# A change to a kernel

A Trainium2 kernel in raw Bass. Each change is traced through the code before it is run; then its result is given, and at the end why.

## The inputs

From the reference program:

~~~python
kernel_name = 'mk_adaln_d2_jaxref_r8_20d611'
~~~

The reference program's inputs, by name, type and shape:

~~~text
L0_attn_x: float32 [8, 256, 256]
L0_attn_Wq: float32 [256, 256]
L0_attn_Wk: float32 [256, 64]
L0_attn_Wv: float32 [256, 64]
L0_attn_Wo: float32 [256, 256]
L0_ffn_W1: float32 [1024, 256]
L0_ffn_W2: float32 [256, 1024]
L0_ffn_W3: float32 [1024, 256]
L0_c: float32 [8, 256]
L0_wmod: float32 [256, 1536]
L1_attn_Wq: float32 [256, 2048]
L1_attn_bq: float32 [2048]
L1_attn_Wk: float32 [256, 128]
L1_attn_bk: float32 [128]
L1_attn_Wv: float32 [256, 128]
L1_attn_bv: float32 [128]
L1_attn_Wo: float32 [2048, 256]
L1_attn_bo: float32 [256]
L1_ffn_gate_w: float32 [16, 256]
L1_ffn_w13: float32 [16, 352, 256]
L1_ffn_w2: float32 [16, 256, 176]
L1_ffn_sw13: float32 [704, 256]
L1_ffn_sw2: float32 [256, 352]
L1_c: float32 [8, 256]
L1_wmod: float32 [256, 1536]
~~~

## The kernel

This version passes the check below. Parts that the changes do not touch are left out, as marked.

~~~python
from contextlib import ExitStack
import concourse.bass as bass
from concourse import mybir
import numpy as np
F32 = mybir.dt.float32
F32R = mybir.dt.float32r
BF16 = mybir.dt.bfloat16
I32 = mybir.dt.int32
ALU = mybir.AluOpType
ACT = mybir.ActivationFunctionType
AX = mybir.AxisListType
P = 128
NB = 8
T = 256
D = 256
KC = D // P
# ... lines 17 to 21 left out
HT = HID // P
EXP = 16
TOPK = 6
INNER = 176
SHARED = 2 * INNER
HALVES = 2 * EXP
SHH = 4
CHAIN_AT = 4
LATE_AT = 10
# ... lines 31 to 41 stand in the diff
C_IDX, C_W = D, D + 1
ROW = 288
XROWS = EXP * REGION + P
AROWS = NTOK + P
HEADS1 = 16
SC0 = DH ** -0.5
# ... lines 48 to 53 left out
F_LT = F_ROW + NT
# ... lines 55 to 91 left out
def route_constants():
# ... lines 93 to 100 left out
    f[:, F_ROW:F_ROW + NT] = np.arange(NT)
    f[:, F_LT:F_LT + EXP * EXP] = (e[None, :] <= e[:, None]).astype(np.float32).reshape(-1)
# ... lines 103 to 111 left out
def wait(eng, sem, b, per, n):
    v = b * per + n
    if v > 0:
        eng.wait_ge(sem, v)
class Order:
    def __init__(self, sem):
        self.sem, self.n = sem, 0
    def __call__(self, eng, ins):
        self.n += 1
        ins.then_inc(self.sem, 1)
        eng.wait_ge(self.sem, self.n)
# ... lines 123 to 126 left out
def h_bank(q):
    return 6 if q < NSH or q % 2 else 3
def y_bank(u):
    return 7 if u < NTT or u % 2 else 4
# ... lines 131 to 137 left out
def adaln_two_layers(nc, x, consts, routeb, routef, padrows, cT, wmod, wq, wk, wv, wo, w13, w2, wk1, wv1, bcol1, wo1,
                     bo1, gate, moe, gate_rows, hs, xs, acc, out):
    ctx = ExitStack()
    with ctx:
# ... lines 142 to 146 left out
        IDT = sb("ident", [P, P])
# ... lines 148 to 150 left out
        ident = IDT[:, :]
# ... lines 152 to 180 left out
        with nc.sbuf_tensor("tile_onehot", [P, NT, EXP], BF16) as OH, nc.sbuf_tensor("tile_y", [P, 4, D], F32) as YS, \
                nc.sbuf_tensor("tile_index", [P, NT], I32) as IX:
            OHT = YS[:, :, :].rearrange("p a d -> p (a d)").bitcast(BF16)[:, 0:NT * EXP].rearrange(
# ... lines 184 to 188 left out
        HB = [sb(f"hid{i}", [P, T]) for i in range(3)]
        HH = [sb(f"hid_high{i}", [P, T], F32R) for i in range(3)]
        HL = [sb(f"hid_low{i}", [P, T], F32R) for i in range(3)]
# ... lines 192 to 204 left out
        ACCR = aliased("acc_rows", [P, NB, SUMS, TT * D])
        WALL = aliased("moe_weights", [P, HALVES, 2, WCOLS], F32R)
        RAWS = [(0, SHH), (SHH, LATE_AT), (10, 14), (14, 18), (18, 24), (24, 32)]
        with ExitStack() as over:
            RAW = [over.enter_context(nc.sbuf_tensor(f"moe_raw{lo}", [P, hi - lo, 2, WCOLS], F32)) for lo, hi in RAWS]
        def raw_half(n):
# ... lines 211 to 216 stand in the diff
                return over.enter_context(nc.sbuf_tensor(name, shape, dt))
            XN2 = s1("xn_1", [P, TT, D])
            HT2 = s1("hT_1", [P, KC, T])
            L1B = s1("attn1", [P, 3, T])
            HR = s1("token_rows", [P, 2, TT, ROW])
            GB2 = s1("gate_b_1", [P, D])
# ... lines 223 to 227 left out
        SETUP = layer0.enter_context(nc.sbuf_tensor("setup_area", [P, 10 * 2 * WCOLS], F32))
# ... lines 229 to 273 left out
        WKEEP = sb("moe_all", [P, HALVES, 2, WCOLS], F32R)
# ... lines 275 to 278 left out
        CC = RFL[:, F_LT - F_ROW:F_LT - F_ROW + NT]
        PS = ctx.enter_context(nc.psum_tensor("psum", [P, 8, 512], F32))
# ... lines 281 to 289 left out
        B_Q, B_K, B_V = (ring[0], OP), GUP[0], ring[3]
# ... lines 291 to 295 left out
        BK = [PS[:, i, :] for i in range(8)]
        B_H2 = B_RT = BK[3]
        RANK = B_RT[:, 2 * EXP:4 * EXP]
        COUNT = B_RT[:, 4 * EXP:5 * EXP]
        def bank1(what, b):
            return BK[3] if b < NB - 2 else BK[{"xnT": 0, "kv": 1, "v": 1, "scores": 0, "probsT": 1, "ctx": 0, "wo": 1}[what]]
# ... lines 302 to 319 left out
        (cs_ready, mod_ps, mod_sb, modT_ps, modc_ready, gr_ready, w2_ps, w2_ping, w2_done, w2_split, w13_split,
         wo1_done, wo1_ps, consts_ready, late_high, early_done) = (sem(n) for n in (
            "cond_ready", "mod_in_psum", "mod_in_sbuf", "modT_in_psum", "mod_cols_ready", "gate_rows_ready",
            "w2_in_psum", "w2_evacuated", "w2_ready", "w2_split", "w13_split", "wo1_ready", "wo1_in_psum", "consts_ready",
            "late_high", "early_done"))
        late_low = sem("late_low")
# ... lines 326 to 328 left out
            return {n: sem(f"{n}_{layer}{which}") for n in some}
        L = [dict(attn=names(0, "a"), ffn=names(0, "f")), dict(attn=names(1, "a"), ffn=names(1, "f"))]
        G0 = NB * HT
        s = {n: sem(n) for n in (
            "q_ps", "k_ps", "v_ps", "rope_done", "qk_rot", "qk_high", "qk_split", "v_done", "kst_ps", "kst_done", "qst_ps",
            "qst_act", "s_ps", "max_done", "nm_split", "nmT_ps", "nmT_done",
# ... lines 335 to 341 stand in the diff
            "lg_ps", "lmax", "lexp", "row_ps", "row_done", "row_set", "selected", "rank_ps", "placed",
            "tail_dve")}
        rows_in = [sem(f"rows_in{c}") for c in range(2)]
        dve_steps, pool_steps = sem("dve_steps"), sem("pool_steps")
        def xtile(b, tt):
            return XA[:, b * TT + tt, :]
# ... lines 348 to 356 left out
        PE0_MAX = {0: [("gu", 1)], 1: [("gu", 2)], 2: [("down", 0), ("gu", 3)], 3: [("down", 1)], 4: [("gu", 4)]}
        PE0_CTX = {0: [("down", 2)], 1: [("gu", 5)], 2: [("down", 3)], 3: [("down", 4)], 4: [("gu", 6)]}
# ... lines 359 to 386 left out
        def _(sp):
# ... lines 388 to 422 left out
            def turn0(ia, jf, nxt):
# ... lines 424 to 427 left out
                if ia == 1:
# ... lines 429 to 431 left out
                    sp.dma_start(RAW[0][:, :, 1, :], moe[:, HALVES:HALVES + SHH, :]).then_inc(ld_early, 16)
# ... lines 433 to 464 left out
            for u in range(3, NTT):
# ... lines 466 to 471 left out
                sp.wait_ge(s["y1_done"], y + 1)
                sp.dma_start(acc[0][y * P:(y + 1) * P, :], YB[y % 2][:, :]).then_inc(sh_stored[y % 2], 16)
            sp.wait_ge(s["tab_ready"], 1)
            def load_tile(i):
# ... lines 476 to 483 left out
                sp.dma_start(XT[:, u % 4, :], xs[bass.ds(row, P), :]).then_inc(ld_tile[u % 4], 16)
            for i in range(4):
                load_tile(i)
                if i < 3:
                    y = NTT - 3 + i
                    sp.wait_ge(s["y1_done"], y + 1)
# ... lines 490 to 493 left out
            for i in range(4, NT):
                load_tile(i)
            for h in range(SUMS):
                sp.wait_ge(added[h], 16 * len(range(h, NT, SUMS)))
# ... lines 498 to 506 left out
        def _(po):
            order = Order(pool_steps)
            order(po, po.memset(HALF[:, :], -0.5))
            def norm(layer, which, b):
# ... lines 511 to 513 left out
                wait(po, m["mv"], b, 1, 1)
                wait(po, m["xn"], b, 1, 0)
                order(po, po.tensor_scalar(ve[:, :], mv[:, :, 1], EPS, None, ALU.add))
                po.tensor_tensor(rs[:, :], ve[:, :], HALF[:, :], ALU.pow).then_inc(m["rstd"], 1)
            def low_tile(j, b, per, high, low):
                i, _ = slot(j, per)
                wait(po, s[high], b, per, j + 1)
                po.tensor_tensor(HL[i][:, :], HB[i][:, :], HH[i][:, :].bitcast(F32), ALU.subtract)\
                    .then_inc(s[low], 1)
            def setup_splits():
                po.wait_ge(w2_split, 1)
                po.tensor_tensor(W2LO[:, :, :], W2F[:, :, :], W2HI[:, :, :].bitcast(F32), ALU.subtract)\
                    .then_inc(w2_split, 1)
                po.wait_ge(w13_split, 1)
                po.tensor_tensor(W13L[:, :, :, :], W13RAW[:, :, :, :], W13H[:, :, :, :].bitcast(F32), ALU.subtract)\
                    .then_inc(w13_split, 1)
            def early(n):
                po.wait_ge(ld_early, 16)
# ... lines 532 to 538 stand in the diff
                po.wait_ge(s["row_done"], b + 1)
                po.wait_ge(s["row_set"], b + 1)
                if b == 0:
                    po.wait_ge(rows_ready, 16 * (NB + 2 * SUMS))
                for tt in range(TT):
                    po.indirect_dma_start(xs[:, :], bass.IndirectOffsetOnAxis(ap=IDX[par][:, tt, k:k + 1], axis=0),
                                          HR[:, par, tt, :], None).then_inc(sent[par], 16)
            def turn0(ia, jf, nxt):
                c1, c2 = chains(ia)
                last = c2 - 1 if c2 else None
                def tile(j):
                    if jf is not None:
                        low_tile(j, jf, HT, "high", "low")
# ... lines 552 to 557 left out
                for j in range(3):
                    tile(j)
                    if last is not None:
                        send(last, 3 + j)
                if 2 <= ia < 2 + SHH:
                    early(ia - 2)
                tile(3)
                def causal(g, part, count):
                    pr = PR[g % 4][:, 0:4 * T].rearrange("p (r t) -> p r t", r=REP)[:, :, 0:P] if part == 0 else \
                        PR[g % 4][:, 4 * T:6 * T].rearrange("p (r t) -> p r t", r=REP)
                    wait(po, s["exp_done"], ia, 2 * KV, count)
                    po.affine_select(out=pr, in_=pr, compare_op=ALU.is_ge, fill=0.0, base=0,
# ... lines 570 to 591 left out
            for i in range(3 * HT):
                if i % 3 == 2:
                    low_tile(i // 3, NB - 1, HT, "high", "low")
# ... lines 595 to 608 left out
            for i in range(NT):
                u = NTT + i
                po.wait_ge(s["weighted"], i + 1)
                po.wait_ge(s["y1_done"], u + 1)
                if i == 0:
                    for par in range(2):
                        po.wait_ge(sh_stored[par], 16 * NTT // 2)
                if i >= SUMS:
                    po.wait_ge(added[i % SUMS], 16 * (i // SUMS))
# ... lines 618 to 620 left out
        def _(act):
# ... lines 622 to 634 left out
            nc.scalar.activation(W2PING.rearrange("p a d -> p (a d)"), PS[:, 4:8, :].rearrange("p b n -> p (b n)"),
                                 ACT.Copy, scale=1.0 / 64).then_inc(w2_ping, 1)
            def high_weights():
# ... lines 638 to 640 left out
                nc.scalar.activation(SELK[:, :, :, :], SELQK[:, S_K - S_Q:S_ALL - S_Q].rearrange("p (c h n) -> p c h n", c=2, h=2),
                                     ACT.Copy).then_inc(act_setup, 1)
                act.wait_ge(w2_done, 1)
                nc.scalar.activation(W2HI[:, :, :], W2F[:, :, :], ACT.Copy).then_inc(w2_split, 1)
            def split_hT(layer, b):
                m = L[layer]["ffn"]
                wait(act, m["hT"], b, 1, 1)
                nc.scalar.activation(HFH[:, :, :], HTT[1][:, :, :], ACT.Copy).then_inc(m["hT_split"], 1)
            def tanh0(b, j):
                wait(act, s["gu_ps"], b, HT, j + 1)
                i, before = slot(j, HT)
                wait(act, s["low"], b, HT, before + 1)
                nc.scalar.activation(HB[i][:, :], GUP[j % 2][:, 0:T], ACT.Tanh, scale=0.5).then_inc(s["tanh"], 1)
            def high_tile(j, b, per, hid, used, high):
                wait(act, s[hid], b, per, j + 1)
                i, before = slot(j, per)
                wait(act, s[used], b, per, before + 1)
                nc.scalar.activation(HH[i][:, :], HB[i][:, :], ACT.Copy).then_inc(s[high], 1)
# ... lines 659 to 671 left out
            def high_qk(b, c):
                rows = P if c < 2 else 64
                wait(act, s["qk_rot"], b, 3, {2: 1, 0: 2, 1: 3}[c])
                nc.scalar.activation(QH[0:rows, c, :], QR[0:rows, c, :], ACT.Copy).then_inc(s["qk_high"], 1)
            def start0(b):
                high_qk(b, 2)
                wait(act, s["v_ps"], b, 1, 1)
                nc.scalar.activation(VA[:, :, :, 0:DH], B_V[:, 0:2 * 64].rearrange("p (t g d) -> p t g d", t=TT, g=KV),
                                     ACT.Copy).then_inc(s["v_done"], 1)
            def chain(what, b):
# ... lines 682 to 690 left out
                if what == "v":
                    wait(act, s["v1T_ps"], b, 1, 1)
                    nc.scalar.activation(V1.rearrange("p i d -> p (i d)"), bank1("v", b)[:, 0:T], ACT.Copy).then_inc(s["v1_done"], 1)
# ... lines 694 to 702 left out
                if what == "ctx":
                    wait(act, s["o1_ps"], b, 1, 1)
                    nc.scalar.activation(OT1, bank1("ctx", b)[:, 0:T], ACT.Copy).then_inc(s["o1_done"], 1)
# ... lines 706 to 717 left out
            def turn0(ia, jf, nxt):
# ... lines 719 to 728 left out
                        high_tile(j, jf, HT, "hid", "down_used", "high")
                def evac_qst(m):
                    wait(act, s["qst_ps"], b, 4, m + 1)
                    half = slice(0, 2) if m % 2 == 0 else slice(2, 4)
                    nc.scalar.activation(QST[:, m // 2, half, :].rearrange("p r t -> p (r t)"), B_QST[m],
                                         ACT.Copy).then_inc(s["qst_act"], 1)
                def evac_nmT(c):
                    wait(act, s["nmT_ps"], b, 2, c + 1)
                    wait(act, rows_in[c], b, 32, 0)
                    nc.scalar.activation(NMT[:, c, :], B_NMT[0:32, 0:T], ACT.Copy).then_inc(s["nmT_done"], 1)
# ... lines 739 to 750 left out
                if b == 0:
                    act.wait_ge(ld_w13, 16)
                    nc.scalar.activation(W13H[:, :, :, :], W13RAW[:, :, :, :], ACT.Copy).then_inc(w13_split, 1)
# ... lines 754 to 769 left out
                for g in range(KV):
# ... lines 771 to 774 left out
                    lo = 0 if g % 2 == 0 else 4 * T
                    nc.scalar.activation(PRP[pair % 2][:, :, lo:lo + 512], SPA.rearrange("p (n c) -> p n c", n=2), ACT.Exp,
# ... lines 777 to 793 left out
                nc.scalar.activation(CXT.rearrange("p k t -> p (k t)"), B_CTXT, ACT.Copy)\
                    .then_inc(s["ctxT_done"], 1)
                if b == 0:
                    act.wait_ge(wo1_ps, 1)
                    nc.scalar.activation(WO1[:, :], FO[:, 0:D], ACT.Copy).then_inc(wo1_done, 1)
# ... lines 799 to 803 left out
            act.wait_ge(consts_ready, 1)
            start0(0)
            layer0_turns(turn0)
            def tile_tanh(q):
                act.wait_ge(s["gu_ps"], G0 + q + 1)
                if q >= 3:
# ... lines 810 to 820 stand in the diff
                act.wait_ge(s["down_used"], G0 + q + 1)
                if u < NTT:
                    if u >= 2:
                        act.wait_ge(sh_stored[u % 2], 16 * (u // 2))
                    to = YB[u % 2][:, :]
                else:
# ... lines 827 to 830 left out
                nc.scalar.activation(to, BK[y_bank(u)][:, 0:D], ACT.Copy).then_inc(s["y1_done"], 1)
            def x_high(u):
                act.wait_ge(s["xT_ps"], u + 1)
                if u >= 2:
                    used = 2 * (u - 2) + 1 if u - 2 < NTT else u - 2 - NTT + NSH
                    act.wait_ge(s["gu_ps"], G0 + used + 1)
                nc.scalar.activation(HFH[:, u % 2, :], BK[a_bank(u)][:, 0:D], ACT.Copy).then_inc(s["x_high"], 1)
            def high_half(n):
                nc.scalar.activation(WALL[:, n, 0, :], raw_half(n), ACT.Copy).then_inc(late_high, 1)
# ... lines 840 to 842 left out
            for i in range(3 * HT):
# ... lines 844 to 846 left out
                if i % 3 == 2:
                    high_tile(j, NB - 1, HT, "hid", "down_used", "high")
# ... lines 849 to 851 left out
            for n, (lo, hi) in enumerate(LOTS):
                act.dma_start(RAW[2 + n][:, :, 1, :], moe[:, lo:hi, :]).then_inc(ld_late[n], 16)
            for q in range(-2, NSH + NT + 1):
                if q + 2 < NSH and q % 2 == 0:
                    x_high((q + 2) // 2)
                if NSH <= q + 2 < NSH + NT:
                    x_high(tile_of(q + 2))
                if 0 <= q + 1 < NSH + NT:
                    tile_tanh(q + 1)
                if 0 <= q < NSH + NT:
# ... lines 862 to 867 stand in the diff
                if n is not None:
                    lot = max(i for i, (lo, _) in enumerate(LOTS) if lo <= n)
                    act.wait_ge(ld_late[lot], 16)
                    high_half(n)
                if q == NSH + 1:
                    act.wait_ge(s["low"], G0 + NSH)
                    act.wait_ge(s["down_used"], G0 + NSH)
# ... lines 875 to 877 left out
                    for n in (1, 0):
                        lo, hi = RAWS[n]
                        act.dma_start(RAW[n][:, :, 1, :], moe[:, lo:hi, :]).then_inc(ld_last, 16)
                if q - NSH in LAST_AT:
                    act.wait_ge(ld_last, 32)
                    high_half(LATE_AT - 1 - LAST_AT.index(q - NSH))
        @block.vector
        def _(dve):
# ... lines 886 to 889 left out
            step(dve.scalar_tensor_tensor(CS[:, :, :, :].rearrange("p l k b -> p (l k b)"),
                                          CS[:, :, :, :].rearrange("p l k b -> p (l k b)"), 1.0,
                                          CT[:, :, :, :].rearrange("p l k b -> p (l k b)"), ALU.add, ALU.mult))
            dve.tensor_scalar(CS[:, :, :, :], CS[:, :, :, :], 0.5, None, ALU.mult).then_inc(cs_ready, 1)
# ... lines 894 to 906 left out
            def norm(layer, which, b, to):
# ... lines 908 to 914 left out
                for tt in range(TT):
                    ins = dve.tensor_scalar(to[:, tt, :], xtile(b, tt), MV[layer][side][:, tt, 0:1],
                                            RS[layer][side][:, tt:tt + 1], ALU.subtract, ALU.mult)
                ins.then_inc(m["xn"], 1)
            def low_hT(layer, b):
                m = L[layer]["ffn"]
                wait(dve, m["hT_split"], b, 2, 1)
                dve.tensor_tensor(HFL[:, :, :], HTT[1][:, :, :], HFH[:, :, :].bitcast(F32), ALU.subtract)\
                    .then_inc(m["hT_split"], 1)
            def residual(b):
# ... lines 925 to 929 left out
                dve.tensor_tensor(Y, B_WO.rearrange("p (t d) -> p t d", t=TT), g, ALU.mult).then_inc(s["wo_read"], 1)
                wait(dve, s["wo_read"], b, 1, 1)
                dve.tensor_tensor(xboth(b), xboth(b), Y, ALU.add).then_inc(m["x_done"], 1)
            def ffn_residual(layer, b, Y, used, per, read, half):
                m = L[layer]["ffn"]
                if half != 1:
                    wait(dve, s[used], b, per, per)
                    wait(dve, m["gate_in"], b, 16, 16)
                    dve.tensor_tensor(Y, FO.rearrange("p (t d) -> p t d", t=TT),
                                      spread(GB_[1][:, :].rearrange("p (a d) -> p a d", a=1), 1, TT), ALU.mult)\
# ... lines 940 to 957 left out
            def gates(l):
# ... lines 959 to 965 left out
                dve.tensor_tensor(GR[:, :, :], GR[:, :, :], GT[:, :, :], ALU.mult).then_inc(gr_ready, 1)
# ... lines 967 to 987 left out
            def rotate(b, c):
                rows, n = (P if c < 2 else 64), {2: 1, 0: 2, 1: 3}[c]
                ps = (B_Q[c] if c < 2 else B_K)[0:rows, :]
# ... lines 991 to 996 left out
                dve.tensor_tensor(RT[0:rows, 1, :], ps[:, T:2 * T], sinT[0:rows, :], ALU.mult).then_inc(s["rope_done"], 1)
                wait(dve, s["rope_done"], b, 3, n)
                dve.tensor_tensor(QR[0:rows, c, :], RT[0:rows, 0, :], RT[0:rows, 1, :], ALU.add).then_inc(s["qk_rot"], 1)
            def low_qk(b, c):
                rows = P if c < 2 else 64
                wait(dve, s["qk_high"], b, 3, {2: 1, 0: 2, 1: 3}[c])
                dve.tensor_tensor(QL[0:rows, c, :], QR[0:rows, c, :], QH[0:rows, c, :].bitcast(F32),
                                  ALU.subtract).then_inc(s["qk_split"], 1)
# ... lines 1005 to 1007 left out
            def hidden0(b, j):
                wait(dve, s["tanh"], b, HT, j + 1)
                hid = HB[slot(j, HT)[0]][:, :]
                order(dve, dve.scalar_tensor_tensor(hid, hid, 1.0, GUP[j % 2][:, 0:T], ALU.add, ALU.mult))
                dve.tensor_tensor(hid, hid, GUP[j % 2][:, T:2 * T], ALU.mult).then_inc(s["hid"], 1)
            def residual0(b, half=None):
                ffn_residual(0, b, RT[:, :, :], "down_used", HT, "ffn0_read", half)
            def turn0(ia, jf, nxt):
# ... lines 1016 to 1079 left out
                def contexts(n):
# ... lines 1081 to 1085 left out
                    for g in range(4):
                        ins = dve.tensor_tensor(
                            CX[:, tt, (4 * q + g) * 32:(4 * q + g + 1) * 32].rearrange("p (r d) -> p r d", r=REP),
                            v[:, g, :, 0:DH],
                            spread(rd[:, g, :].rearrange("p (r o) -> p r o", o=1), 2, DH), ALU.mult)
# ... lines 1091 to 1126 left out
            def gated(q):
                hid, bank = HB[q % 3][:, 0:INNER], BK[g_bank(q)]
                dve.wait_ge(s["tanh"], G0 + q + 1)
                dve.scalar_tensor_tensor(hid, hid, 1.0, bank[:, 0:INNER], ALU.add, ALU.mult).then_inc(s["act1"], 1)
                dve.wait_ge(s["act1"], q + 1)
                if q < NSH:
                    dve.tensor_tensor(hid, hid, bank[:, INNER:WIDE], ALU.mult).then_inc(s["hid"], 1)
                else:
                    i = q - NSH
                    dve.wait_ge(s["weighted"], i + 1)
                    dve.scalar_tensor_tensor(hid, hid, CC[:, i:i + 1], bank[:, INNER:WIDE], ALU.mult, ALU.mult)\
# ... lines 1138 to 1154 stand in the diff
                                  negate=True).then_inc(s["lmax"], 1)
            def route(b, st):
                wait(dve, s["lexp"], b, TT, TT)
                st(dve, dve.reciprocal(RZ[:, :], ZZ[:, :]))
                for tt in range(TT):
                    ins = dve.tensor_scalar(S18[:, tt, 0:EXP], SE[:, tt, :], RZ[:, tt:tt + 1], None, ALU.mult)
# ... lines 1161 to 1168 left out
            def route2(b, st):
# ... lines 1170 to 1172 left out
                st(dve, dve.tensor_tensor(CW[:, :, :], S18[:, :, 0:EXP], SEL[:, :, :], ALU.mult))
# ... lines 1174 to 1179 left out
                for tt in range(TT):
                    row = HR[:, b % 2, tt, :]
                    dve.tensor_copy(row[:, C_IDX:C_IDX + 1], RF[:, F_TOK + TT * b + tt:F_TOK + TT * b + tt + 1])
                    ins = dve.tensor_scalar(row[:, C_W:C_W + EXP], CW[:, tt, :], WS[:, tt:tt + 1], 0.5, ALU.mult, ALU.mult)
                ins.then_inc(s["row_set"], 1)
            def place(b, st):
# ... lines 1186 to 1188 left out
                st(dve, dve.tensor_tensor(PO[:, :, :], PO[:, :, :], SEL[:, :, :], ALU.mult))
# ... lines 1190 to 1193 left out
            def tables(st):
# ... lines 1195 to 1204 left out
                st(dve, dve.tensor_tensor(CMP[:, :, :], spread(tiles.rearrange("p (a e) -> p a e", a=1), 1, EXP), lt, ALU.mult))
                st(dve, dve.tensor_reduce(ends, CMP[:, :, :], AX.X, ALU.add))
                st(dve, dve.tensor_tensor(starts, ends, tiles, ALU.subtract))
                st(dve, dve.tensor_scalar(done, ends, col, None, ALU.is_le))
                st(dve, dve.tensor_reduce(TS[:, 0:1], done, AX.X, ALU.add))
                st(dve, dve.tensor_tensor(done, done, tiles, ALU.mult))
                st(dve, dve.tensor_reduce(TS[:, 1:2], done, AX.X, ALU.add))
                st(dve, dve.tensor_scalar(TS[:, 2:3], TS[:, 0:1], float(REGION // P), col, ALU.mult, ALU.add))
                st(dve, dve.tensor_tensor(TS[:, 2:3], TS[:, 2:3], TS[:, 1:2], ALU.subtract))
                st(dve, dve.tensor_scalar(TAB[:, 0:1], TS[:, 2:3], float(P), float(EXP * REGION), ALU.mult, ALU.min))
                st(dve, dve.tensor_scalar(TS[:, 3:4], TS[:, 0:1], float(EXP - 1), -1.0, ALU.min, ALU.mult))
                dve.tensor_scalar(TAB[:, 1:2], TS[:, 3:4], float(EXP - 1), None, ALU.add).then_inc(s["tab_ready"], 1)
            def onehot(st):
                at = spread(RFL[:, 0:NT].rearrange("p (i a) -> p i a", a=1), 2, EXP)
                ends, starts = (spread(TE[:, i:i + 1, :], 1, NT) for i in (1, 2))
                st(dve, dve.tensor_tensor(OH[:, :, :], at, starts, ALU.is_ge))
                st(dve, dve.tensor_tensor(OHT, at, ends, ALU.is_ge))
                dve.tensor_tensor(OH[:, :, :], OH[:, :, :], OHT, ALU.subtract).then_inc(s["onehot"], 1)
                dve.wait_ge(s["onehot"], 1)
            def chain(what, b):
# ... lines 1225 to 1234 left out
                if what == "max":
# ... lines 1236 to 1238 left out
                    dve.tensor_scalar(NMB1, NM1, SC1, None, ALU.mult).then_inc(s["nmb1"], 1)
                if what == "softmax":
                    wait(dve, s["exp1"], b, TT, TT)
                    order(dve, dve.reciprocal(RDN1, DEN1))
                    for tt in range(TT):
                        ins = dve.tensor_scalar(x1(b)[:, tt, :], x1(b)[:, tt, :], RDN1[:, tt:tt + 1], None, ALU.mult)
# ... lines 1245 to 1250 left out
                if what == "wo_add":
# ... lines 1252 to 1254 left out
                    order(dve, dve.tensor_tensor(Y, Y, spread(GB2[:, :].rearrange("p (a d) -> p a d", a=1), 1, TT), ALU.mult))
# ... lines 1256 to 1272 left out
            layer0_turns(turn0)
            mean(0, "ffn", NB - 1)
            norm(0, "ffn", NB - 1, XN[1])
            residual0(NB - 2)
            low_hT(0, NB - 1)
# ... lines 1278 to 1283 stand in the diff
            def weight(i):
                u = NTT + i
                dve.wait_ge(ld_tile[u % 4], 16 * (u // 4 + 1))
                w = XT[:, u % 4, C_W:C_W + EXP]
                dve.tensor_tensor_reduce(w, w, OH[:, i, :], 1.0, 0.0, ALU.mult, ALU.add, CC[:, i:i + 1])
                dve.tensor_copy(IX[:, i:i + 1], XT[:, u % 4, C_IDX:C_IDX + 1]).then_inc(s["weighted"], 1)
            def x_low(u):
                dve.wait_ge(s["x_high"], u + 1)
                dve.tensor_tensor(HFL[:, u % 2, :], BK[a_bank(u)][:, 0:D], HFH[:, u % 2, :].bitcast(F32), ALU.subtract)\
                    .then_inc(s["x_low"], 1)
            for q in range(-2, NSH + NT):
                if q + 2 < NSH and q % 2 == 0:
                    x_low((q + 2) // 2)
                if NSH <= q + 2 < NSH + NT:
                    x_low(tile_of(q + 2))
                    weight(q + 2 - NSH)
                if 0 <= q + 1 < NSH + NT:
# ... lines 1301 to 1308 left out
                if q - NSH in LAST_AT:
                    low_half(LATE_AT - 1 - LAST_AT.index(q - NSH))
            dve.wait_ge(gates_stored, 16 * (2 + NB))
            for b in range(NB):
# ... lines 1313 to 1317 left out
                order(dve, dve.tensor_tensor(v, v, spread(GBALL[:, b:b + 1, :], 1, TT), ALU.mult))
                dve.tensor_tensor(xboth(b), xboth(b), v, ALU.add).then_inc(s["tail_dve"], 1)
        @block.tensor
        def _(pe):
            mm = nc.tensor.matmul
            def xnT(layer, which, b, bank, src=None):
# ... lines 1324 to 1326 left out
                for k in range(KC):
                    for tt in range(TT):
                        ins = nc.tensor.transpose(bank[:, k * T + tt * P:k * T + (tt + 1) * P],
                                                  (XN[side] if src is None else src)[:, tt, k * P:(k + 1) * P], ident)
                ins.then_inc(m["xnT"], 1)
            def product3(out, terms, low_ready=None):
                first = True
                for mi, wi in ((0, 0), (0, 1), (1, 0)):
                    if mi == 1 and low_ready is not None:
                        low_ready()
                    for n, (w, m) in enumerate(terms):
                        last = mi == 1 and n == len(terms) - 1
                        ins = mm(out, w[wi], m[mi], start=first, stop=last)
                        first = False
                return ins
            def mod_rows(l, c):
                for k in range(KC):
                    ins = mm(B_MOD[l][c][0:NB, :], CS[:, l, k, :], WMOD[:, l, k, c * 512:(c + 1) * 512],
                             start=(k == 0), stop=(k == KC - 1))
                ins.then_inc(mod_ps, 1)
            def mod_cols(l):
                pe.wait_ge(mod_sb, 3 * l + 3)
                for a in range(2):
                    for sc in range(2):
                        for k in range(KC):
                            col = (3 * a + sc) * D + k * P
                            at = ((a * 2 + sc) * KC + k) * NB
                            ins = nc.tensor.transpose(B_MODT[l][:, at:at + NB], MODR[:, col:col + P], ident[0:NB, 0:NB])
# ... lines 1355 to 1368 left out
            def gu0(b, j):
                if j == 0:
                    wait(pe, L[0]["ffn"]["hT_split"], b, 2, 1)
                    low = lambda: wait(pe, L[0]["ffn"]["hT_split"], b, 2, 2)
                else:
                    low = None
                wait(pe, s["hid"], b, HT, j - 1)
# ... lines 1376 to 1380 left out
            def down(b, j, low, used, read, per, W):
                wait(pe, s[low], b, per, j + 1)
# ... lines 1383 to 1386 left out
                for tt in range(TT):
                    for n, (hid, w) in enumerate(((HH, W[0]), (HH, W[1]), (HL, W[0]))):
                        ins = mm(FO[:, tt * D:(tt + 1) * D], hid[slot(j, per)[0]][:, tt * P:(tt + 1) * P], w,
                                 start=(j == 0 and tt == 0 and n == 0), stop=(j == per - 1 and n == 2),
                                 skip_group_check=True)
# ... lines 1392 to 1415 left out
            def chain(what, b, after=None, count=None):
                last = b >= NB - 2
# ... lines 1418 to 1490 left out
            def turn0(ia, jf, nxt):
# ... lines 1492 to 1528 left out
                if jf is not None:
                    wait(pe, s["hid"], jf, HT, 0)
# ... lines 1531 to 1604 left out
                def pv(g):
# ... lines 1606 to 1608 left out
                    for r in range(REP):
                        mm(o[32 * r:32 * r + 32, :], VA[:, 0, g, :], pr[:, r * T:(r + 1) * T], start=True, stop=False,
                           skip_group_check=True)
# ... lines 1612 to 1622 left out
                for g in range(KV):
                    c, first = g // 4, g // 2 * 2
# ... lines 1625 to 1629 left out
                    st(SPA[:, 0:512], first, 0 if g % 2 == 0 else 2)
                    st(SPA[:, 512:1024], first + 1, 0 if g % 2 == 0 else 2).then_inc(s["st_ps"], 1)
# ... lines 1632 to 1647 left out
                    if b == 0 and g >= KV // 2:
                        if g == KV // 2:
                            pe.wait_ge(ld_wo1, 16)
                        for h in range((g - KV // 2) * 4, (g - KV // 2) * 4 + 4):
                            ins = mm(FO[:, 0:D], ident, WO1RAW[:, h, :], start=(h == 0), stop=(h == HEADS1 - 1))
# ... lines 1653 to 1658 left out
                def ctx_back(n):
# ... lines 1660 to 1664 left out
                    for g in range(4):
                        ins = nc.tensor.transpose(B_OT[n][:, g * P:(g + 1) * P], OS[:, 4 * q + g, tt * P:(tt + 1) * P], ident)
# ... lines 1667 to 1676 left out
                if nxt is not None:
                    if jf is not None:
                        wait(pe, s["hid"], jf, HT, HT - 1)
                    proj_k(nxt)
                wait(pe, s["ctx_done"], b, 4, 4)
                for k in range(KC):
                    for tt in range(TT):
                        ins = nc.tensor.transpose(B_CTXT[:, k * T + tt * P:k * T + (tt + 1) * P],
                                                  CX[:, tt, k * P:(k + 1) * P], ident)
# ... lines 1686 to 1689 left out
                    proj_v(nxt)
                if b == 0:
                    pe.wait_ge(ld_rest, 112)
                wait(pe, s["ctxT_done"], b, 1, 1)
                for tt in range(TT):
                    for k in range(KC):
# ... lines 1696 to 1707 stand in the diff
                b = same_bank(q, g_bank)
                if b >= 0:
                    pe.wait_ge(s["hid"], G0 + b + 1)
                u = tile_of(q)
                bank = BK[g_bank(q)][:, 0:WIDE]
                pe.wait_ge(s["x_low"], u + 1)
                x = lambda k, lo: (HFL if lo else HFH)[:, u % 2, k * P:(k + 1) * P]
# ... lines 1715 to 1721 stand in the diff
                        .rearrange("p a n -> p (a n)")
                terms(bank, x, w).then_inc(s["gu_ps"], 1)
            def hid_back(q):
                pe.wait_ge(s["hid"], G0 + q + 1)
# ... lines 1726 to 1733 stand in the diff
                u = tile_of(q)
# ... lines 1735 to 1750 stand in the diff
                if b >= 0:
                    pe.wait_ge(s["x_low"], b + 1)
                for k in range(KC):
                    ins = nc.tensor.transpose(BK[a_bank(u)][:, k * P:(k + 1) * P], XT[:, u % 4, k * P:(k + 1) * P], ident)
                ins.then_inc(s["xT_ps"], 1)
            proj_k(0)
# ... lines 1757 to 1776 left out
            for q in range(-2, NSH + NT + 1):
                i = q - NSH
                if q + 2 < NSH and q % 2 == 0:
                    xT((q + 2) // 2)
                if NSH <= q + 2 < NSH + NT:
# ... lines 1782 to 1785 left out
                if i == -1:
                    pe.wait_ge(late_low, NLATE)
                if i == LAST_USED:
                    pe.wait_ge(late_low, HALVES)
                if 0 <= q + 1 < NSH + NT:
# ... lines 1791 to 1793 left out
                if 0 <= q < NSH + NT:
# ... lines 1795 to 1797 left out
def kernel(**inputs):
# ... lines 1799 to 1802 left out
    def swapped(w):
        w = w.reshape(D, -1, 2, DH // 2)
        return w[:, :, ::-1, :].reshape(D, -1)
    def rows(*parts):
        w = np.stack(parts)
        return w.reshape(len(parts), -1, P, w.shape[-1]).transpose(2, 1, 0, 3)
    def one(w):
        return rows(w)[:, :, 0, :]
    w13 = np.concatenate([a["L1_ffn_w13"], a["L1_ffn_sw13"].reshape(2, 2, INNER, D).transpose(1, 0, 2, 3)
                          .reshape(2, WIDE, D)])
# ... lines 1813 to 1819 stand in the diff
        "x": a["L0_attn_x"].reshape(NB * T, D),
        "consts": shape_constants(),
        "routeb": routeb,
        "routef": routef,
        "padrows": padrows,
        "cT": rows(a["L0_c"].T, a["L1_c"].T).transpose(0, 2, 1, 3),
        "wmod": rows(a["L0_wmod"], a["L1_wmod"]).transpose(0, 2, 1, 3),
        "wq": rows(a["L0_attn_Wq"], swapped(a["L0_attn_Wq"])),
        "wk": rows(a["L0_attn_Wk"], swapped(a["L0_attn_Wk"])),
        "wv": one(a["L0_attn_Wv"]),
        "wo": one(a["L0_attn_Wo"]),
        "w13": rows(a["L0_ffn_W1"].T, a["L0_ffn_W3"].T),
# ... lines 1832 to 1838 left out
        "moe": halves.reshape(HALVES + SHH, P, WCOLS).transpose(1, 0, 2),
# ... lines 1840 to 1849 left out
    return r.results[0]["out_x"].reshape(NB, T, D)
~~~

## The check

Each version is built for the chip and then run in the instruction-level simulator with its race detector on. The run must end, and the outputs must be finite and agree with the reference within bounds. A version can fail by a data race, a semaphore race, a deadlock, NaN or inf, wrong values, a read of memory that it has not written, or a refusal by the build. The simulator fills memory that was never written with NaN and refuses most reads of bytes that still belong to an earlier tile.

## Change 1, to the kernel above

~~~diff
--- before.py
+++ after.py
@@ -31,11 +31,12 @@
 PROBS_AT = 8192
 WIDE = 2 * INNER
 WCOLS = WIDE + D
-HK = INNER // 2
+HB_ROWS = P // 2
+HA_ROWS = INNER - HB_ROWS
 REGION = NB * T
 NTOK = NB * T
 PAIRS = NTOK * TOPK
-NT = PAIRS // P + EXP
+NT = PAIRS // P + EXP - 1
 NSH = NB * TT * 2
 NTT = NB * TT
 SUMS = 3
@@ -211,6 +212,9 @@
             i = max(i for i, (lo, _) in enumerate(RAWS) if lo <= n)
             return RAW[i][:, n - RAWS[i][0], 1, :]
         WE = WALL[:, :, :, :].rearrange("p (e k) h c -> p e (k h c)", k=2)
+        def down_both(eng, n):
+            both = WALL[HB_ROWS:P, n, 0, WIDE:WCOLS]
+            return eng.tensor_tensor(both, raw_half(n)[HB_ROWS:P, WIDE:WCOLS], both.bitcast(F32), ALU.subtract)
         with ExitStack() as over:
             over.enter_context(nc.sbuf_tensor("chain_start", [P, CHAIN_AT * 2 * WCOLS], F32))
             def s1(name, shape, dt=F32):
@@ -335,7 +339,7 @@
             "st_ps", "exp_done", "masked", "pv_ps", "o_done", "oT_ps", "ctx_done", "ctxT_ps", "ctxT_done",
             "wo_ps", "wo_read",
             "gu_ps", "tanh", "hid", "high", "low", "down_used", "ffn0_read",
-            "act1", "hidT_ps", "y1_done",
+            "act1", "twice", "hidT_ps", "y1_done",
             "xT_ps", "x_high", "x_low", "weighted", "tab_ready", "onehot",
             "kv1_ps", "kv1_done", "v1T_ps", "v1_done", "s1_ps", "nmb1", "exp1", "p1_norm", "pT1_ps", "pT1_done",
             "o1_ps", "o1_done", "wo1_ps", "wo1_read",
@@ -532,7 +536,9 @@
                 hi = WALL[:, n, 0, :]
                 po.tensor_copy(hi, raw_half(n)).then_inc(early_done, 1)
                 po.wait_ge(early_done, 2 * n + 1)
-                po.tensor_tensor(WALL[:, n, 1, :], raw_half(n), hi.bitcast(F32), ALU.subtract).then_inc(early_done, 1)
+                cols = WCOLS if n % 2 == 0 else WIDE
+                po.tensor_tensor(WALL[:, n, 1, 0:cols], raw_half(n)[:, 0:cols], hi[:, 0:cols].bitcast(F32), ALU.subtract)\
+                    .then_inc(early_done, 1)
             def send(b, k):
                 par = b % 2
                 po.wait_ge(s["placed"], b + 1)
@@ -810,11 +816,15 @@
                     act.wait_ge(s["hidT_ps"], q - 2)
                 nc.scalar.activation(HB[q % 3][:, 0:INNER], BK[g_bank(q)][:, 0:INNER], ACT.Tanh, scale=0.5)\
                     .then_inc(s["tanh"], 1)
+            def tile_twice(q):
+                act.wait_ge(s["hid"], G0 + q + 1)
+                hid = HB[q % 3]
+                nc.scalar.activation(hid[:, INNER:INNER + HB_ROWS], hid[:, HA_ROWS:INNER], ACT.Copy).then_inc(s["twice"], 1)
             def tile_high(q):
                 act.wait_ge(s["hidT_ps"], q + 1)
                 if q >= 3:
                     act.wait_ge(s["down_used"], G0 + q - 2)
-                nc.scalar.activation(HH[q % 3][0:HK, :], BK[h_bank(q)][0:HK, 0:T], ACT.Copy,
+                nc.scalar.activation(HH[q % 3][:, :], BK[h_bank(q)][:, 0:T], ACT.Copy,
                                      scale=0.5 if q < NSH else 1.0).then_inc(s["high"], 1)
             def tile_y(u):
                 q = 2 * u + 1 if u < NTT else u - NTT + NSH
@@ -862,6 +872,8 @@
                     tile_high(q)
                 if 0 <= q - 1 and (q - 1 >= NSH or q % 2 == 0):
                     tile_y(tile_of(q - 1))
+                if 0 <= q + 1 < NSH + NT:
+                    tile_twice(q + 1)
                 for what, b in SH_ACT.get(q, ()):
                     chain(what, b)
                 n = late_at(q)
@@ -1138,17 +1150,21 @@
                         .then_inc(s["hid"], 1)
             def tile_low(q):
                 dve.wait_ge(s["high"], G0 + q + 1)
-                hi, ps = HH[q % 3][0:HK, :].bitcast(F32), BK[h_bank(q)][0:HK, 0:T]
+                hi, ps = HH[q % 3][:, :].bitcast(F32), BK[h_bank(q)][:, 0:T]
                 if q < NSH:
-                    dve.scalar_tensor_tensor(HL[q % 3][0:HK, :], ps, 0.5, hi, ALU.mult, ALU.subtract).then_inc(s["low"], 1)
+                    dve.scalar_tensor_tensor(HL[q % 3][:, :], ps, 0.5, hi, ALU.mult, ALU.subtract).then_inc(s["low"], 1)
                 else:
-                    dve.tensor_tensor(HL[q % 3][0:HK, :], ps, hi, ALU.subtract).then_inc(s["low"], 1)
+                    dve.tensor_tensor(HL[q % 3][:, :], ps, hi, ALU.subtract).then_inc(s["low"], 1)
             lows = [0]
             def low_half(n):
                 lows[0] += 1
                 dve.wait_ge(late_high, lows[0])
-                dve.tensor_tensor(WALL[:, n, 1, :], raw_half(n), WALL[:, n, 0, :].bitcast(F32), ALU.subtract)\
-                    .then_inc(late_low, 1)
+                cols = WCOLS if n % 2 == 0 else WIDE
+                ins = dve.tensor_tensor(WALL[:, n, 1, 0:cols], raw_half(n)[:, 0:cols], WALL[:, n, 0, 0:cols].bitcast(F32),
+                                        ALU.subtract)
+                if n % 2:
+                    ins = down_both(dve, n)
+                ins.then_inc(late_low, 1)
             def max2(b):
                 wait(dve, s["lg_ps"], b, 1, 1)
                 dve.tensor_reduce(LMX[:, :], B_RT[:, 0:TT * EXP].rearrange("p (t e) -> p t e", t=TT), AX.X, ALU.max,
@@ -1278,6 +1294,9 @@
             for i in range(3 * HT):
                 if i % 3 == 1:
                     hidden0(NB - 1, i // 3)
+                if i in (4, 7):
+                    dve.wait_ge(early_done, 2 * SHH)
+                    down_both(dve, {4: 1, 7: 3}[i]).then_inc(early_done, 1)
                 for what, b in FIN_DVE.get(i, ()):
                     chain(what, b)
             residual0(NB - 1)
@@ -1696,12 +1715,11 @@
                         ins = mm(B_WO[:, tt * D:(tt + 1) * D], CXT[:, k, tt * P:(tt + 1) * P], WO[:, k, :],
                                  start=(k == 0), stop=(k == KC - 1))
                 ins.then_inc(s["wo_ps"], 1)
-            def terms(out, x, w, first=True, last=True):
+            def terms(out, x, w):
                 n = 0
                 for xs_, ws in ((0, 0), (0, 1), (1, 0)):
                     for k in range(KC):
-                        ins = mm(out, x(k, xs_), w(k, ws), start=(first and n == 0), stop=(last and n == 5),
-                                 skip_group_check=True)
+                        ins = mm(out, x(k, xs_), w(k, ws), start=(n == 0), stop=(n == 5), skip_group_check=True)
                         n += 1
                 return ins
             def gate_up(q, expert):
@@ -1715,7 +1733,7 @@
                 if q < NSH:
                     half = q % 2
                     if q < 2:
-                        pe.wait_ge(early_done, 2 * SHH)
+                        pe.wait_ge(early_done, 2 * SHH + 2)
                     w = lambda k, lo: WALL[:, 2 * half + k, lo, 0:WIDE]
                 else:
                     w = lambda k, lo: WE[:, bass.ds(expert, 1), (2 * k + lo) * WCOLS:(2 * k + lo) * WCOLS + WIDE]\
@@ -1726,8 +1744,10 @@
                 b = same_bank(q, h_bank)
                 if b >= 0:
                     pe.wait_ge(s["low"], G0 + b + 1)
-                for k in range(2):
-                    ins = nc.tensor.transpose(BK[h_bank(q)][0:HK, k * P:(k + 1) * P], HB[q % 3][:, k * HK:(k + 1) * HK], ident)
+                hid = HB[q % 3]
+                nc.tensor.transpose(BK[h_bank(q)][:, 0:P], hid[:, 0:P], ident)
+                pe.wait_ge(s["twice"], q + 1)
+                ins = nc.tensor.transpose(BK[h_bank(q)][:, P:2 * P], hid[:, HA_ROWS:HA_ROWS + P], ident)
                 ins.then_inc(s["hidT_ps"], 1)
             def tile_down(q, expert):
                 pe.wait_ge(s["low"], G0 + q + 1)
@@ -1735,16 +1755,22 @@
                 b = same_bank(u, y_bank)
                 if b >= 0:
                     pe.wait_ge(s["y1_done"], b + 1)
-                x = lambda k, lo: (HL if lo else HH)[q % 3][0:HK, k * P:(k + 1) * P]
+                out, hi, lo = BK[y_bank(u)][:, 0:D], HH[q % 3], HL[q % 3]
                 first = last = True
                 if q < NSH:
                     half = q % 2
                     first, last = half == 0, half == 1
-                    w = lambda k, lo: WALL[0:HK, 2 * half + k, lo, WIDE:WCOLS]
+                    w = lambda k, low, rows: WALL[0:rows, 2 * half + k, low, WIDE:WCOLS]
                 else:
-                    w = lambda k, lo: WE[0:HK, bass.ds(expert, 1), (2 * k + lo) * WCOLS + WIDE:(2 * k + lo + 1) * WCOLS]\
+                    w = lambda k, low, rows: WE[0:rows, bass.ds(expert, 1), (2 * k + low) * WCOLS + WIDE:(2 * k + low + 1) * WCOLS]\
                         .rearrange("p a n -> p (a n)")
-                terms(BK[y_bank(u)][:, 0:D], x, w, first, last).then_inc(s["down_used"], 1)
+                A, B = HA_ROWS, HB_ROWS
+                mm(out, hi[0:A, 0:P], w(0, 0, A), start=first, stop=False, skip_group_check=True)
+                mm(out, hi[0:A, 0:P], w(0, 1, A), start=False, stop=False, skip_group_check=True)
+                mm(out, hi[:, P:2 * P], w(1, 0, P), start=False, stop=False, skip_group_check=True)
+                mm(out, lo[0:A, 0:P], w(0, 0, A), start=False, stop=False, skip_group_check=True)
+                mm(out, lo[0:B, P:2 * P], w(1, 0, B), start=False, stop=last, skip_group_check=True)\
+                    .then_inc(s["down_used"], 1)
             def xT(u):
                 pe.wait_ge(ld_tile[u % 4], 16 * (u // 4 + 1))
                 b = same_bank(u, a_bank)
@@ -1813,7 +1839,9 @@
     down = np.concatenate([a["L1_ffn_w2"], a["L1_ffn_sw2"].reshape(D, 2, INNER).transpose(1, 0, 2)])
     halves = np.zeros((EXP + 2, KC, P, WCOLS), w13.dtype)
     halves[:, :, :, 0:WIDE] = w13.transpose(0, 2, 1).reshape(EXP + 2, KC, P, WIDE)
-    halves[:, :, 0:HK, WIDE:] = down.transpose(0, 2, 1).reshape(EXP + 2, KC, HK, D)
+    down = down.transpose(0, 2, 1)
+    halves[:, 0, 0:HA_ROWS, WIDE:] = down[:, 0:HA_ROWS, :]
+    halves[:, 1, 0:HB_ROWS, WIDE:] = halves[:, 1, HB_ROWS:P, WIDE:] = down[:, HA_ROWS:, :]
     halves = np.concatenate([halves[EXP - 1::-1], halves[EXP:]])
     routeb, routef, padrows = route_constants()
     arrays = {
~~~

### Trace

1. Hunks in order.
 - Constants: `HK` (88) goes. `HB_ROWS`=64 and `HA_ROWS`=112 arrive; `NT` goes from 112 to 111.
 - `down_both`: rows 64..127 of `WALL[n,0]`, columns 352..607, in place.
 - Semaphore `twice`.
 - Pool `early`: low part over 608 columns for even n, 352 for odd.
 - ACT `tile_twice`: `HB[q%3]` columns 112..175 to 176..239. `tile_high` takes all 128 rows.
 - ACT loop: `tile_twice(q + 1)` after `tile_y`.
 - DVE `tile_low` takes all rows; `low_half` is split and may call `down_both`.
 - DVE final loop: `down_both` for n=1 and n=3, `early_done` +2.
 - PE: `terms` loses two arguments; `gate_up` waits for 10; `hid_back` does two 128-wide transposes with a `twice` wait between; `tile_down` has five matmuls.
 - Host: `halves` is filled differently.

2. NT. PAIRS = 2048*6 = 12288 = 96*128. With 16 experts the tile count is a sum of ceilings, at most floor((12288+16*127)/128) = floor(111.875) = 111, so no tile is lost. `CC` takes 111 of the 256 `F_LT` columns. `OHT` takes 1776 of 2048 bf16 elements. The drain `16 * len(range(h, NT, SUMS))` gives 37 for each h. `LAST_USED`, `LAST_AT` and the table loads are left out.

3. Transposes. The first puts hidden units 0..127 in bank columns 0..127. The second reads `hid[:, HA_ROWS:HA_ROWS + P]`, columns 112..239: rows 0..63 are units 112..175, and rows 64..127 are columns 176..239, the copy. `HB` is 256 wide. Does `tile_high` now read PSUM that was never written? Both transposes have 128 output rows, so 128 x 256 is filled with finite data. The two share a bank, but neither accumulates, so the cleared bits do no harm.

4. Products in `tile_down`.
 - Units 0..111: hi·w(0,0), hi·w(0,1) and lo·w(0,0), K=112.
 - Units 112..175: `hi[:, P:2 * P]` against `w(1, 0, P)`, K=128: upper rows give hi·high, lower rows give hi·(what `down_both` left). `lo[0:B, ...]` then gives lo·high with K=64.
 - If the lower rows hold the low weights, all three products of each unit are present. Start and stop sit on the first matmul of half 0 and the last of half 1 for the shared expert, and on the first and fifth for a routed tile. All operands start at partition 0, and matmuls start and complete in program order, so one increment on the fifth covers the five.

5. Do the lower rows really hold low weights? The host writes `halves[:, 1, HB_ROWS:P, WIDE:]` equal to rows 0..63, down units 112..175. The high copy covers 128 rows, then `down_both` writes raw minus high there. The raw appears to share bytes with `WALL[n,1]`: same shape, loads to index 1, and `raw_half` reads index 1. A full-width low write would destroy the raw first. For odd n the low write stops at `WIDE`, so columns 352..607 are still raw. `w(1,1)` is never read for the down part, and `gate_up` reads only 0:WIDE. Parity of n equals k, since halves come two per expert and reversal acts on experts. Rows 112..127 of k=0 stay zero and are not read.

6. Legality of `down_both`: two SBUF inputs and the output all start at partition 64. The two-input hang the Trainium skill describes needs inputs starting in different quadrants; these agree. In-place with the same pattern reads each element before its own write. Output is F32R like the high copy.

7. `early_done`. Pool reaches 2 per n, 8 after n=3; its last wait is `2 * n + 1` = 7. DVE waits for 8 at i=4, goes to 9, waits 8 again at i=7 and goes to 10. Can a DVE increment meet a Pool wait? No: DVE adds only after all eight. PE's first `gate_up` waits `2 * SHH + 2` = 10, before any shared down matmul. The loop reaches i=7: `("gu", 6)` implies HT of at least 7. Pool's early runs for ia 2..5, finished without DVE's later help.

8. `low_half` increments `late_low` once per n, so `HALVES` still holds. For odd n the increment sits on the second DVE instruction. The Trainium skill calls this engine's queue strict FIFO, and an instruction whose output quadrant differs from the previous one is held until earlier ones finish: the second starts at quadrant 2, the first at 0. The first's write is therefore done when the count rises. `late_high` was waited for before both.

9. Reloading RAW[0] at q=33: ACT waits `down_used` G0+32. That follows PE's wait for 10, hence DVE's raw reads of n=1 and 3.

10. `HB` reuse. `tile_twice(q)` waits `hid` G0+q+1 and writes columns 176..239. For q=3, the previous reader is `hid_back(0)`; ACT waited `hidT_ps` >= 1 in `tile_tanh(3)`, and that increment is on the second transpose. For q=0..2 the last earlier readers are layer 0's Pool and ACT; `gu_ps` comes after PE's layer-0 downs, which wait `low`. Could `tanh(3)` overwrite `hid` while `twice(0)` reads it? It waits for the transpose, which waited `twice` 1. That closes it.

11. `HH`/`HL` at 128 rows: `tile_high(q)` waits `down_used` G0+q-2, and `tile_low` follows `high`. Bank 6 or 3 now takes its fourth quadrant; reuse waits on `low`, which follows both readers. Whether any chain buffer aliases the newly used rows or columns is in left-out lines.

12. Deadlock. ACT trip q: tanh(q+1), high(q), y(q-1), twice(q+1). The last needs `gated(q+1)` from DVE, which needs tanh(q+1), already issued.
 - q=-1: tanh(0), twice(0); PE's `gate_up(0)` needs 10, which DVE gave earlier.
 - q=32: twice(33) needs DVE past `weight(2)`, whose load follows y1_done of y=14, given in ACT's trip 30.
 - q=141: `tile_high(141)` runs and twice(142) is in range; the last is twice(142) for 143 tiles, matching `hid_back(142)`'s wait for 143.
 - The chains and `high_half` come after twice in ACT. DVE's gated(q+1) comes under `if 0 <= q + 1`, but that line and the chain lists are left out.

13. Weighing. No printed line fails. The riskiest new access is `down_both` overwriting high weights in place from raw that shares bytes with low; `cols = WCOLS if n % 2 == 0 else WIDE` and the wait for 10 close it. Remaining doubt is in hidden schedules and aliases. The forecast is a pass.

Verdict before the run: it passes the check (chance of passing: 82 in 100).

### Result

The version passed the check. It also gave the right result on a Trainium2 chip.

## Why change 1 passed

A near version failed with a data race:

~~~text
RaceCondition: Serialization hazard (Pool instruction with Q7 core 4 reading SBUF partitions 64-79 then Pool instruction with Q7 core 0 reading SBUF partitions 64-79): the earlier instruction is Pool instruction #97 and engine Pool is only synchronized with Pool instructions through #96 when the current instruction issues; two Q7 cores both reading, or both writing, the same 16 SBUF partitions at the same time can corrupt data and hang the Pool engine (seen on trn2 hardware). Make the Pool engine wait for the earlier instruction's completion before it issues the current one.
Earlier instruction:
[cut]
~~~

From that version to this one (the hunks that bear on the fault; one other is left out):

~~~diff
--- before.py
+++ after.py
@@ -213,11 +213,7 @@
             return RAW[i][:, n - RAWS[i][0], 1, :]
         WE = WALL[:, :, :, :].rearrange("p (e k) h c -> p e (k h c)", k=2)
-        def low_parts(eng, n):
-            hi, lo, raw = WALL[:, n, 0, :], WALL[:, n, 1, :], raw_half(n)
-            if n % 2 == 0:
-                return eng.tensor_tensor(lo, raw, hi.bitcast(F32), ALU.subtract)
-            eng.tensor_tensor(lo[:, 0:WIDE], raw[:, 0:WIDE], hi[:, 0:WIDE].bitcast(F32), ALU.subtract)
-            both = hi[HB_ROWS:P, WIDE:WCOLS]
-            return eng.tensor_tensor(both, raw[HB_ROWS:P, WIDE:WCOLS], both.bitcast(F32), ALU.subtract)
+        def down_both(eng, n):
+            both = WALL[HB_ROWS:P, n, 0, WIDE:WCOLS]
+            return eng.tensor_tensor(both, raw_half(n)[HB_ROWS:P, WIDE:WCOLS], both.bitcast(F32), ALU.subtract)
         with ExitStack() as over:
             over.enter_context(nc.sbuf_tensor("chain_start", [P, CHAIN_AT * 2 * WCOLS], F32))
@@ -541,5 +537,7 @@
                 po.tensor_copy(hi, raw_half(n)).then_inc(early_done, 1)
                 po.wait_ge(early_done, 2 * n + 1)
-                low_parts(po, n).then_inc(early_done, 1)
+                cols = WCOLS if n % 2 == 0 else WIDE
+                po.tensor_tensor(WALL[:, n, 1, 0:cols], raw_half(n)[:, 0:cols], hi[:, 0:cols].bitcast(F32), ALU.subtract)\
+                    .then_inc(early_done, 1)
             def send(b, k):
                 par = b % 2
@@ -1292,4 +1295,7 @@
                 if i % 3 == 1:
                     hidden0(NB - 1, i // 3)
+                if i in (4, 7):
+                    dve.wait_ge(early_done, 2 * SHH)
+                    down_both(dve, {4: 1, 7: 3}[i]).then_inc(early_done, 1)
                 for what, b in FIN_DVE.get(i, ()):
                     chain(what, b)
@@ -1728,5 +1734,5 @@
                     half = q % 2
                     if q < 2:
-                        pe.wait_ge(early_done, 2 * SHH)
+                        pe.wait_ge(early_done, 2 * SHH + 2)
                     w = lambda k, lo: WALL[:, 2 * half + k, lo, 0:WIDE]
                 else:
~~~

The easiest place to break was the step that writes the low down weights into rows 64..127. `down_both` begins at `HB_ROWS` = 64, while the Pool instructions printed in `early` begin at partition 0.

In the near version, `low_parts(po, n)` ran both subtractions on Pool for odd n: the first over `lo[:, 0:WIDE]` from partition 0, the second from partition 64, with no wait between. Counted from the start partition, core 4 serves 64..79 in the first and core 0 serves them in the second. That is the message's pair, likely at n=1, the first odd half; it says Pool was synchronized only through #96 and the earlier instruction is #97. The rule comes from the message: two Q7 cores reading the same 16 partitions need a completion wait between the instructions. Issue order on Pool does not give it.

Here, of the two subtractions, Pool keeps only `po.tensor_tensor(WALL[:, n, 1, 0:cols], ...)`, start 0. The step from 64 is issued by `down_both(dve, {4: 1, 7: 3}[i])`, after `dve.wait_ge(early_done, 2 * SHH)`, which is 8, the count that Pool reaches with its four high copies and four low subtractions. Each of the two adds one, and `pe.wait_ge(early_done, 2 * SHH + 2)`, which is 10, holds the matmuls until both are done.

The trace in hindsight. The forecast was right. Step 7 decided it: Pool reaches 8, the vector engine takes `early_done` to 9 and 10, and the matmuls wait for 10; the recount agrees. The trace did not ask why this step is issued on the vector engine and not on Pool, so the core-to-partition hazard shown by the near version was not examined; step 6 checks the vector engine's two-input hang and the in-place order, and step 7 the counts.

Step 5's shared bytes between raw and low are inferred from matching shapes and index 1, as the alias lines are left out. Step 10 on layer 0's readers, step 11 on aliases and step 12 on the chain lists rest on left-out lines; the pass settles them for this schedule in the simulator, and the chip run gave the right result.

To carry over. When a change adds a Pool instruction that starts at another partition than its neighbour on Pool, check whether two Q7 cores then serve the same 16 partitions and whether Pool waits for the earlier one to complete; if the work moves to another engine, check that the semaphore counts cover it.
